# Multi-head self-attention with per-batch conditioned queries and keys, plus residual

A Trainium2 kernel in raw Bass, and a series of changes to it. Each change is traced through the code, then its result is given.

The kernel runs 32 groups, each one batch and four heads, as five engine programs ordered only by semaphores. TensorE projects q, k and v from float32r high and low parts in three products per chunk, and the sync engine's DMAs stack the parts of q and k into the slots of `Qs` and `Ks` (for one late group into `Xh` and `Xl`). A first pass of score matmuls gives row maxima on VectorE, which go back as two extra rows of the stacked q against rows of -1 in k. A second pass gives shifted scores; ScalarE writes their exponentials to `Pt` or `Pt2`, and TensorE multiplies them with `V`. GpSimd, VectorE and TensorE add up the exponentials, VectorE inverts the sums, normalises and adds value bias and residual (GpSimd finishes half of the last group), and DMAs from the sync and scalar queues store the rows.

## The inputs

The reference program's inputs, by name, type and shape:

~~~text
x: float32 [8, 512, 512]
cond_1024: float32 [8, 512]
L0_cond_Wq: float32 [512, 512]
L0_cond_bq: float32 [512]
L0_cond_Wk: float32 [512, 512]
L0_cond_bk: float32 [512]
L0_cond_Wv: float32 [512, 512]
L0_cond_bv: float32 [512]
~~~

## The kernel

This version passes the check below.

~~~python
from contextlib import ExitStack
import concourse.bass as bass
from concourse import mybir
F32 = mybir.dt.float32
F32R = mybir.dt.float32r
ALU = mybir.AluOpType
ACT = mybir.ActivationFunctionType
AXX = mybir.AxisListType.X
P = 128
B, S, D = 8, 512, 512
H, HD = 16, 32
KC = D // P
G = B * KC
NSLOT = 3
NB = 2
SLOTS = 16
SCALE = float(HD) ** -0.5
FIN = 4
HALF = S // 2
WARM, V_AHEAD, Q_LO_BEHIND, OPENING = 4, 8, 22, 25
FIRST_ORDER = ((0, 0, 6), (1, 0, 3), (0, 6, 12), (1, 3, 12))
FIRST_MAXIMA = (0, 1, 1, 1, 2, 1, 1, 1, 1, 1, 1, 1, 1, 1, 1, 1)
MAX_LEAD = 9
FIRST_PROJ = (1, 2, 3, 3, 3, 3, 3, 2, 2, 2, 2, 2, 2, 2, 2, 2)
PROJ = (1, 1, 2, 2, 3, 3, 3, 3, 3, 3, 3, 2, 2, 2, 2, 1)
VALUES_AT, TOTALS_BEHIND = 1, 1
TURN_AT = 8
V_AT, X_COND_AT, X_AT, Q_HI_AT, K_HI_AT = 6, 2, 4, 10, 16
Q_LO_AT, K_LO_AT = 11, 17
FINISH_AT = (1, 1, 1, 1)
SUMS_AT = (4, 6)
BIAS_AT = 3
EARLY = 7
MAXIMA = ((1, 1, 1, 2, 1, 0, 2, 0, 1, 1, 1, 1, 2, 1, 0, 2),
          (1, 1, 2, 1, 1, 1, 0, 2, 0, 2, 0, 2, 1, 1, 1, 1),
          (1, 2, 2, 2, 0, 2, 0, 2, 0, 1, 1, 2, 1, 1, 1, 1),
          (1, 1, 1, 1, 2, 0, 0, 1, 0, 2, 1, 1, 0, 2, 1, 1),
          (1, 0, 1, 1, 1, 1, 1, 1, 0, 1, 1, 0, 1, 0, 0, 1),
          (1, 1, 0, 1, 1, 1, 0, 1, 1, 1, 0, 0, 0, 0, 0, 0))
LATE = (("q", 28), ("k", 28), ("q", 29), ("k", 29), ("q", 30), ("k", 30), ("q", 31), ("k", 31),
        ("v", 28), ("v", 29), ("v", 30), ("v", 31))
LATE_PROJ = ((1, 0, 3, 4, 4, 3, 3, 3, 0, 4, 1, 2, 3, 1, 2, 4),
             (0, 0, 4, 0, 4, 4, 1, 5, 1, 3, 1, 3, 2, 1, 1, 1),
             (2, 1, 5, 2, 4, 3, 2, 4, 4, 0, 3, 3, 1, 2, 1, 1),
             (1, 0, 1, 2, 4, 1, 5, 3, 1, 3, 2, 1, 2, 3, 1, 1),
             (1, 2, 1, 2, 0, 0, 0, 0, 0, 0, 0, 0, 0, 0, 0, 0))
LATE_HI = ((4, 10), (15, 22), (31, 34), (39, 43))
LATE_LO = ((5, 13), (16, 24), (32, 34), (40, 47))
LATE_V = (50, 57, 67, 69)
END_VALUES_AT = ((5, 13), (15,), (3, 7))
END_TURN_AT = 5
END_SUMS_AT = 11
POOL_ADDS = 2
END_BANKS = ((1, 7, 3), (2, 12, 4))
LAST_EARLY = (0, 1)
LAST_ORDER = (0, 2, 3)
def cond_attention(nc, xT, condT, wqT, wkT, wvT, biasT, outT):
    with ExitStack() as ctx:
        def sb(name, shape, dt=F32):
            return ctx.enter_context(nc.sbuf_tensor(name, shape, dt))
        def sem(name):
            return ctx.enter_context(nc.semaphore(name))
        Qs = sb("Qs", [P, NSLOT, 4, S], F32R)
        Ks = sb("Ks", [P, NSLOT, 4, S], F32R)
        Pt = sb("Pt", [P, KC, 4, S])
        A = sb("A", [P, 4, S])
        room = nc.sbuf_base
        sb("weights", [P, 6, KC, D])
        after = room + 4 * 4 * KC * D
        Wh = nc.alloc_sbuf_tensor_at("Wh", [P, 2, KC, D], F32R, offset=room)
        Wl = nc.alloc_sbuf_tensor_at("Wl", [P, 2, KC, D], F32R, offset=room + 4 * 2 * KC * D)
        Wvh = nc.alloc_sbuf_tensor_at("Wvh", [P, KC, D], F32R, offset=after)
        Wvl = nc.alloc_sbuf_tensor_at("Wvl", [P, KC, D], F32R, offset=after + 4 * KC * D)
        Pt2 = nc.alloc_sbuf_tensor_at("Pt2", [P, KC, 4, S], F32, offset=room)
        A2 = nc.alloc_sbuf_tensor_at("A2", [P, 4, S], F32, offset=after)
        ends = nc.alloc_sbuf_tensor_at("ends", [P, 4, S], F32, offset=after + 4 * KC * D)
        Xh = sb("Xh", [P, 2, KC, S], F32R)
        Xl = sb("Xl", [P, 2, KC, S], F32R)
        V = sb("V", [P, 2, KC, D])
        xr = sb("xr", [P, 2, S])
        hi = sb("hi", [P, 2, S], F32R)
        lo = sb("lo", [P, 2, S], F32R)
        res = sb("res", [P, S])
        rr = sb("rr", [P, S])
        ot = sb("ot", [P, S])
        rc = sb("rc", [P, 16])
        mf = sb("mf", [P, 2, 16])
        mx = sb("mx", [P, 2, 32], F32R)
        mt = sb("mt", [P, 2, 32])
        ones = sb("ones", [P, HD])
        cond = sb("cond", [P, KC, B])
        cT = sb("cT", [P, KC, 32])
        sel = sb("sel", [P, 32])
        part_sums = sb("part_sums", [P, 2, 4, 16])
        bqk = sb("bqk", [P, 3, KC])
        b2 = sb("b2", [P, 2, KC])
        vb = sb("vb", [P, KC, B])
        bank = [ctx.enter_context(nc.psum_tensor(f"bank{i}", [P, 512], F32)) for i in range(8)]
        MXB = bank[0:2]
        STB = bank[2:4]
        OB = bank[4:6]
        RB = bank[6:8]
        d_c = sem("d_c")
        d_b = sem("d_b")
        d_w = [[sem(f"d_w{i}{kc}") for kc in range(KC)] for i in range(3)]
        d_x0 = [sem(f"d_x0{kc}") for kc in range(KC)]
        d_x = [sem(f"d_x{i}") for i in range(2)]
        d_st = [[sem(f"d_st{i}{qk}") for qk in range(2)] for i in range(NSLOT + 1)]
        d_mr = [sem(f"d_mr{i}") for i in range(2)]
        d_ks = sem("d_ks")
        d_res = sem("d_res")
        d_res_last = sem("d_res_last")
        d_out = sem("d_out")
        p_sel = sem("p_sel")
        p_ks = sem("p_ks")
        p_cT = sem("p_cT")
        p_w = sem("p_w")
        p_x = sem("p_x")
        p_mh = sem("p_mh")
        p_ml = sem("p_ml")
        p_a = sem("p_a")
        a_tc = sem("a_tc")
        a_w = sem("a_w")
        a_wv = sem("a_wv")
        a_x = sem("a_x")
        a_xc = sem("a_xc")
        a_hi = sem("a_hi")
        a_v = sem("a_v")
        a_e = sem("a_e")
        v_c = sem("v_c")
        v_z = sem("v_z")
        v_b2 = sem("v_b2")
        v_vb = sem("v_vb")
        v_w = sem("v_w")
        v_x = sem("v_x")
        v_lo = sem("v_lo")
        v_mx = sem("v_mx")
        v_mt = sem("v_mt")
        v_s = sem("v_s")
        v_f = sem("v_f")
        v_a = sem("v_a")
        v_mh = sem("v_mh")
        v_ml = sem("v_ml")
        a_rb = sem("a_rb")
        v_h = sem("v_h")
        p_h = sem("p_h")
        t_tc = sem("t_tc")
        t_vb = sem("t_vb")
        t_pj = sem("t_pj")
        t_vj = sem("t_vj")
        t_mx = sem("t_mx")
        t_st = sem("t_st")
        t_pv = sem("t_pv")
        t_l = sem("t_l")
        wdram = [wqT, wkT, wvT]
        wraw = [Pt[:, 0, :, :], Pt[:, 1, :, :], V[:, 1, :, :]]
        xraw = Pt[:, 3, :, :]
        turns = {}
        AHEAD = {("q", 1): STB[0], ("k", 1): STB[1]}
        def ring_bank(use):
            return AHEAD[use] if use in AHEAD else RB[turns[use] % NB]
        def freed(use):
            kind, g = use
            return {"q": (v_lo, 2 * g + 1), "k": (v_lo, 2 * g + 2), "v": (a_v, g + 1)}[kind]
        def v_bank():
            return ring_bank(("v", G - 1))
        def other_bank():
            return ring_bank(("v", G - 2))
        st_bank_of, st_bank_before, last_use = [], [], [-4, -3, -2, -1]
        for u in range(SLOTS * G):
            n = 2
            for i, slot, banks in END_BANKS:
                if u >= SLOTS * (G - 4 + i) + slot:
                    n = banks
            i = min(range(n), key=lambda i: last_use[i])
            st_bank_of.append(i)
            st_bank_before.append(last_use[i])
            last_use[i] = u
        def st_bank(u):
            return (STB + [v_bank(), MXB[1]])[st_bank_of[u]] if u >= SLOTS * (G - 3) else STB[st_bank_of[u]]
        def o_bank(g):
            return {G - 3: other_bank(), G - 2: OB[1], G - 1: OB[0]}[g] if g >= G - 3 else OB[g % 2]
        def sums_bank(g):
            return MXB[0] if g == G - 2 else o_bank(G - 3)
        def hi_part(qk, g):
            return A[:, qk, :].bitcast(F32R) if g == 1 else hi[:, qk, :]
        def lo_part(qk, g):
            return A[:, 2 + qk, :].bitcast(F32R) if g == 1 else lo[:, qk, :]
        def parts_before(g):
            return {0: None, 1: None, 2: 0}.get(g, g - 1)
        def stack_home(g):
            if g < G - 4:
                return g % NSLOT, g // NSLOT + 1
            return (NSLOT, 1) if g == G - 4 else ((g - 4) % NSLOT, (g - 4) // NSLOT + 2)
        def stack_before(g):
            return g - NSLOT if g < G - 4 else g - 4
        def stack_landed(e, qk, g):
            home, n = stack_home(g)
            e.wait_ge(d_st[home][qk], 16 * (3 * n + (n - 1 if qk == 0 else 0)))
        def stacked(qk, g):
            home, _ = stack_home(g)
            return (Xh, Xl)[qk][:, 0, :, :] if home == NSLOT else (Qs, Ks)[qk][:, home, :, :]
        def maxima_at(t, n):
            return FIRST_MAXIMA[n] if t == 0 else 1 if t < G - EARLY else MAXIMA[t - (G - EARLY)][n] if t < G - 1 else 0
        def exponentials(g):
            return Pt2 if g in (G - 3, G - 1) else Pt
        def added_up(g):
            return {G - 4: V[:, 0, :, :], G - 3: A2[:, :, :], G - 1: V[:, 0, :, :]}.get(g, A[:, :, :])
        def res_rows(g):
            i = g - (G - 4)
            return (hi, lo)[i // 2][:, i % 2, :].bitcast(F32) if i >= 0 else res[:, :]
        def out_rows(g):
            return ends[:, g - (G - 4), :] if g >= G - 4 else ot[:, :]
        def st_unit(g, kc, j):
            return SLOTS * g + 4 * kc + j + 1
        def finished(g, i):
            return FIN * g + i
        def due(t, n, at, ahead, first=0):
            g = t - at // SLOTS + ahead
            return g if n == at % SLOTS and first <= g < G else None
        def projected(t, n, at, late_at):
            for g in (t + 3, t + 2):
                if 3 <= g < G - 4 and SLOTS * (g - 3) + at == SLOTS * t + n:
                    return g
            for g, slot in enumerate(late_at, G - 4):
                if SLOTS * (G - EARLY) + slot == SLOTS * t + n:
                    return g
            return None
        def tensor_program(e):
            order = []
            def take(use):
                if use in AHEAD:
                    return ring_bank(use)
                turns[use] = len(order)
                order.append(use)
                if len(order) > NB:
                    e.wait_ge(*freed(order[-1 - NB]))
                return ring_bank(use)
            def x_wait(b, kc):
                if b == 0:
                    e.wait_ge(v_x, kc + 1)
                else:
                    e.wait_ge(p_x, KC * (b - 1) + kc + 1)
            def project_qk(qk, g, n):
                b, c = divmod(g, KC)
                kc, i = divmod(n, 3)
                use = ("qk"[qk], g)
                if n == 0:
                    take(use)
                if g == 0 and kc > 1:
                    i = (0, 2, 1)[i]
                if b == 0 and kc == 0:
                    weights_wait(qk, c, i)
                if g == 0 and qk == 0 and i < 2:
                    e.wait_ge((a_x, v_x)[i], kc + 1)
                if b >= 1 and c == 0 and qk == 0 and i == 0:
                    x_wait(b, kc)
                w, x = ((Wh, Xh), (Wh, Xl), (Wl, Xh))[i]
                m = e.matmul(ring_bank(use)[:, :], w[:, qk, c, kc * P:(kc + 1) * P], x[:, b % 2, kc, :],
                             start=(n == 0), stop=(n == 11))
                if n == 11:
                    m.then_inc(t_pj, 1)
            def weights_wait(qk, c, i):
                if i == 0:
                    e.wait_ge(a_w, 2 * c + qk + 1)
                elif i == 2 and c < 2:
                    e.wait_ge(v_w, 2 * c + qk + 1)
                elif i == 2:
                    e.wait_ge(p_w, KC + 2 * (c - 2) + qk + 1)
            def warm_up():
                e.wait_ge(v_c, 1)
                for i in range(WARM):
                    e.matmul(MXB[0][:, 0:256], res[:, 0:P], res[:, 0:256], start=True, stop=True)
            def condition():
                e.wait_ge(p_cT, 1)
                for kc in range(KC):
                    e.wait_ge(d_w[2][kc], 16)
                for kc in range(KC):
                    m = e.matmul(OB[1][32 * kc:32 * kc + 32, :], cT[:, kc, :], wraw[2][:, kc, :], start=True, stop=True)
                m.then_inc(t_tc, 1)
            def condition_sum(bk):
                e.wait_ge(p_sel, 5)
                e.wait_ge(a_tc, 1)
                for c in range(KC):
                    for j in range(4):
                        m = e.matmul(bk[32 * j:32 * j + 32, 32 + c * B:32 + (c + 1) * B],
                                     rr[:, c * P + 32 * j:c * P + 32 * j + 32], sel[:, 0:B], start=True, stop=True)
                m.then_inc(t_vb, 1)
            def project_v(g, n):
                b, c = divmod(g, KC)
                kc, i = divmod(n, 3)
                use = ("v", g)
                if n == 0:
                    take(use)
                if i == 0 and g == 0:
                    e.wait_ge(p_w, kc + 1)
                if i == 0 and c == 0:
                    x_wait(b, kc)
                x, w = ((Xh, Wvh), (Xl, Wvh), (Xh, Wvl))[i]
                m = e.matmul(ring_bank(use)[:, :], x[:, b % 2, kc, c * P:(c + 1) * P], w[:, kc, :],
                             start=(n == 0), stop=(n == 11))
                if n == 11:
                    m.then_inc(t_vj, 1)
            def project(kind, g, n):
                if kind == "v":
                    project_v(g, n)
                else:
                    project_qk("qk".index(kind), g, n)
            def maxima(u, total=None):
                g, m = divmod(u, SLOTS)
                qc, j = divmod(m, 4)
                q, k = stacked(0, g), stacked(1, g)
                if u >= 2:
                    e.wait_ge(v_mx, u - 1)
                if total is not None:
                    e.wait_ge(v_f, finished(total, 1))
                if m == 0:
                    stack_landed(e, 0, g)
                    stack_landed(e, 1, g)
                    if g < NSLOT:
                        e.wait_ge(p_ks, g + 1)
                        e.wait_ge(v_z, g + 1)
                    if g == G - 4:
                        e.wait_ge(d_ks, 48)
                e.matmul(MXB[u % 2][:, :], q[:, j, qc * P:(qc + 1) * P], k[:, j, :],
                         start=True, stop=True).then_inc(t_mx, 1)
            def scores(g, n):
                kc, j = divmod(n, 4)
                q, k = stacked(0, g), stacked(1, g)
                if n == 0:
                    e.wait_ge(d_mr[g % 2], 64 * (g // 2 + 1))
                u = SLOTS * g + n
                if st_bank_before[u] >= 0:
                    e.wait_ge(a_e, st_bank_before[u] + 1)
                elif u < 2:
                    e.wait_ge(v_lo, 3 + u)
                elif st_bank_of[u] == 2:
                    e.wait_ge(a_v, G)
                else:
                    e.wait_ge(v_mx, SLOTS * G)
                e.matmul(st_bank(u)[:, :], k[:, j, kc * P:(kc + 1) * P], q[:, j, :],
                         start=True, stop=True).then_inc(t_st, 1)
            def values(g, chunks):
                b, c = divmod(g, KC)
                if 0 in chunks:
                    if g == G - 3:
                        e.wait_ge(v_ml, 1)
                    elif g >= G - 2:
                        e.wait_ge(v_f, finished(g - 3, FIN))
                    elif g >= 2:
                        e.wait_ge(v_f, finished(g - 2, FIN))
                if g == 1 and 0 in chunks:
                    e.wait_ge(v_vb, 1)
                for kc in chunks:
                    if c == 0:
                        e.wait_ge(a_v, KC * b + kc + 1)
                    e.wait_ge(a_e, st_unit(g, kc, 3))
                    for j in range(4):
                        h = 4 * c + j
                        m = e.matmul(o_bank(g)[32 * j:32 * j + 32, :], V[:, b % 2, kc, h * HD:(h + 1) * HD],
                                     exponentials(g)[:, kc, j, :], start=(kc == 0), stop=(kc == KC - 1))
                    m.then_inc(t_pv, 1)
            def totals(g, bk):
                e.wait_ge(v_s, 2 * (g + 1))
                for j in range(4):
                    m = e.matmul(bk[32 * j:32 * j + 32, 0:16], sel[:, :], part_sums[:, g % 2, j, :],
                                 start=True, stop=True)
                m.then_inc(t_l, 1)
            def end_totals(g):
                e.wait_ge(v_mx, SLOTS * G)
                e.wait_ge(v_f, finished(g - 1, 1))
                totals(g, MXB[0])
            def last_sums(g, parts):
                for kc in parts:
                    if kc == 0:
                        if g == G - 1:
                            e.wait_ge(v_f, finished(G - 3, FIN))
                            e.wait_ge(v_a, 1)
                        else:
                            e.wait_ge(v_f, finished(G - 3, 1))
                            e.wait_ge(p_a, 3 * g + POOL_ADDS)
                    else:
                        e.wait_ge(a_e, st_unit(g, kc, 3))
                    for j in range(4):
                        m = e.matmul(sums_bank(g)[32 * j:32 * j + 32, :], ones[:, :],
                                     added_up(g)[:, j, :] if kc == 0 else exponentials(g)[:, kc, j, :],
                                     start=(kc == 0), stop=(kc == KC - 1))
                if KC - 1 in parts:
                    m.then_inc(t_l, 1)
            warm_up()
            for qk, n0, n1 in FIRST_ORDER:
                for n in range(n0, n1):
                    project_qk(qk, 0, n)
            for qk in (0, 1):
                for n in range(12):
                    project_qk(qk, 1, n)
            condition()
            first = [(k, g, n) for k, g in (("v", 0), ("v", 1), ("v", 2), ("q", 2), ("k", 2)) for n in range(12)]
            for k, g, n in first[:V_AHEAD]:
                project(k, g, n)
            done = V_AHEAD
            for u in range(OPENING):
                maxima(u)
                for k, g, n in first[done:done + 2]:
                    project(k, g, n)
                done += 2
            for k, g, n in first[done:]:
                project(k, g, n)
            u, held = OPENING, None
            for t in range(G):
                i = t - (G - 3)
                if t < G - EARLY:
                    work = [(k, t + 3, n) for k in "vqk" for n in range(12)]
                    done = 0
                elif t == G - EARLY:
                    work = [(k, g, n) for k, g in LATE for n in range(12)]
                    done = 0
                for n in range(SLOTS):
                    scores(t, n)
                    count = 0
                    if t < G - EARLY:
                        count = (PROJ if t else FIRST_PROJ)[n]
                    elif t < G - 2:
                        count = LATE_PROJ[t - (G - EARLY)][n]
                    todo = work[done:done + count]
                    done += len(todo)
                    for m in range(maxima_at(t, n)):
                        if m > 0:
                            for k, g, p in todo[:1]:
                                project(k, g, p)
                            todo = todo[1:]
                        maxima(u, held)
                        u, held = u + 1, None
                    for k, g, p in todo:
                        project(k, g, p)
                    if i < 0 and n == VALUES_AT and t >= 1:
                        values(t - 1, range(TOTALS_BEHIND))
                        if t >= 2:
                            e.wait_ge(v_mx, u - 1)
                            totals(t - 2, MXB[u % 2])
                            held = t - 2
                        values(t - 1, range(TOTALS_BEHIND, KC))
                        if t == 1:
                            condition_sum(OB[1])
                    elif i < 0:
                        pass
                    elif i == 0 and n == END_VALUES_AT[i][0]:
                        values(t - 1, (0, 1, 2, 3) if len(END_VALUES_AT[i]) == 1 else (0, 1))
                    elif n == END_VALUES_AT[i][0]:
                        values(t - 1, (0,))
                        end_totals(t - 3)
                        values(t - 1, (1, 2, 3) if len(END_VALUES_AT[i]) == 1 else (1,))
                    elif n in END_VALUES_AT[i] and t < G - 1:
                        values(t - 1, (2, 3))
                    elif n in END_VALUES_AT[i]:
                        values(t - 1, (2,))
                        end_totals(G - 3)
                        values(t - 1, (3,))
                    if t == G - 1 and n == END_SUMS_AT:
                        values(G - 1, LAST_EARLY)
                        last_sums(G - 2, (0,) + tuple(range(POOL_ADDS + 1, KC)))
            last_sums(G - 1, LAST_ORDER)
            values(G - 1, tuple(range(len(LAST_EARLY), KC)))
        def scalar_program(e):
            def w_hi(qk, c):
                e.wait_ge(d_w[qk][c], 16)
                e.activation(Wh[:, qk, c, :], wraw[qk][:, c, :], ACT.Copy).then_inc(a_w, 1)
            def wv_hi(kc):
                e.wait_ge(d_w[2][kc], 16)
                e.activation(Wvh[:, kc, :], wraw[2][:, kc, :], ACT.Copy).then_inc(a_wv, 1)
            def x0_hi(kc):
                e.wait_ge(d_x0[kc], 16)
                e.activation(Xh[:, 0, kc, :], xraw[:, kc, :], ACT.Identity, bias=cond[:, kc, 0:1]).then_inc(a_x, 1)
            def x_cond(b, kc):
                n = KC * (b - 1) + kc
                x = xr[:, n % 2, :]
                e.wait_ge(d_x[n % 2], 16 * (n // 2 + 1))
                e.activation(x, x, ACT.Identity, bias=cond[:, kc, b:b + 1]).then_inc(a_xc, 1)
            def x_hi(b, kc):
                n = KC * (b - 1) + kc
                e.wait_ge(a_xc, n + 1)
                if b >= 2 and kc == 0:
                    e.wait_ge(t_pj, 2 * KC * (b - 1))
                    e.wait_ge(t_vj, KC * (b - 1))
                e.activation(Xh[:, b % 2, kc, :], xr[:, n % 2, :], ACT.Copy).then_inc(a_x, 1)
            def copy_part():
                e.wait_ge(t_tc, 1)
                e.activation(rr[:, :], OB[1][:, :], ACT.Copy).then_inc(a_tc, 1)
            def qk_hi(qk, g):
                b, c = divmod(g, KC)
                e.wait_ge(t_pj, 2 * g + qk + 1)
                if qk == 0 and g == 0:
                    e.wait_ge(v_b2, 1)
                if (before := parts_before(g)) is not None:
                    stack_landed(e, qk, before)
                e.activation(hi_part(qk, g), ring_bank(("qk"[qk], g))[:, :], ACT.Identity,
                             bias=b2[:, qk, c:c + 1]).then_inc(a_hi, 1)
            def v_copy(g):
                b, c = divmod(g, KC)
                e.wait_ge(t_vj, g + 1)
                if b >= 2 and c == 0:
                    e.wait_ge(t_pv, KC * KC * (b - 1))
                e.activation(V[:, b % 2, c, :], ring_bank(("v", g))[:, :], ACT.Copy).then_inc(a_v, 1)
            def exps(g, n):
                kc, j = divmod(n, 4)
                u = SLOTS * g + n
                if n == 0 and g == G - 3:
                    e.wait_ge(t_pj, 2 * G)
                elif j == 0 and g >= 1 and g != G - 3:
                    before = g - 1 if g < G - 3 else g - 2
                    e.wait_ge(t_pv, KC * before + kc + 1)
                    e.wait_ge(p_a, 3 * before + max(kc, 1))
                if g == 0 and j == 3 and kc < 2:
                    e.wait_ge(p_w, KC + 3 + kc)
                e.wait_ge(t_st, u + 1)
                e.activation(exponentials(g)[:, kc, j, :], st_bank(u)[:, :], ACT.Exp, scale=SCALE).then_inc(a_e, 1)
            e.dma_start(cond[:, :, :], condT).then_inc(d_c, 16)
            e.wait_ge(v_c, 1)
            e.activation(rc[:, :], res[:, 0:16], ACT.Copy)
            e.wait_ge(d_c, 16)
            x0_hi(0)
            w_hi(0, 0)
            x0_hi(1)
            w_hi(1, 0)
            x0_hi(2)
            x0_hi(3)
            w_hi(0, 1)
            qk_hi(0, 0)
            w_hi(1, 1)
            wv_hi(0)
            qk_hi(1, 0)
            for kc in range(1, KC):
                wv_hi(kc)
            qk_hi(0, 1)
            qk_hi(1, 1)
            copy_part()
            w_hi(0, 2)
            w_hi(1, 2)
            v_copy(0)
            for kc in (0, 1):
                x_cond(1, kc)
                x_hi(1, kc)
            v_copy(1)
            w_hi(0, 3)
            w_hi(1, 3)
            v_copy(2)
            x_cond(1, 2)
            x_hi(1, 2)
            qk_hi(0, 2)
            e.wait_ge(v_mt, 1)
            rows = stacked(0, 0)[96:98, :, :].rearrange("h j (q a i) -> h (j q) a i", a=4, i=32)
            for a in (2, 3):
                e.dma_start(rows[:, :, a, :].bitcast(F32), mt[32 * a:32 * a + 32, 0, :]).then_inc(d_mr[0], 16)
            qk_hi(1, 2)
            for t in range(G):
                for n in range(SLOTS):
                    exps(t, n)
                    if (g := projected(t, n, V_AT, LATE_V)) is not None:
                        v_copy(g)
                    if (g := due(t, n, X_COND_AT, 3, 3)) is not None and g + KC < G:
                        x_cond(g // KC + 1, g % KC)
                    if (g := due(t, n, X_AT, 3, 3)) is not None and g + KC < G:
                        x_hi(g // KC + 1, g % KC)
                    if (g := projected(t, n, Q_HI_AT, [at[0] for at in LATE_HI])) is not None:
                        qk_hi(0, g)
                    if (g := projected(t, n, K_HI_AT, [at[1] for at in LATE_HI])) is not None:
                        qk_hi(1, g)
            g = G - 1
            b, c = divmod(g, KC)
            half = res_rows(g)[:, 0:HALF]
            e.wait_ge(d_res_last, 64)
            e.activation(half, half, ACT.Identity, bias=vb[:, c, b:b + 1]).then_inc(a_rb, 1)
            e.wait_ge(p_h, 1)
            e.dma_start(outT[b, c * P:(c + 1) * P, 0:HALF], out_rows(g)[:, 0:HALF]).then_inc(d_out, 16)
        def vector_program(e):
            def w_lo(qk, c):
                e.wait_ge(a_w, 2 * c + qk + 1)
                e.tensor_tensor(Wl[:, qk, c, :], wraw[qk][:, c, :], Wh[:, qk, c, :].bitcast(F32),
                                ALU.subtract).then_inc(v_w, 1)
            def x0_lo(kc):
                e.wait_ge(a_x, kc + 1)
                e.scalar_tensor_tensor(Xl[:, 0, kc, :], xraw[:, kc, :], cond[:, kc, 0:1], Xh[:, 0, kc, :].bitcast(F32),
                                       ALU.add, ALU.subtract).then_inc(v_x, 1)
            def no_maxima(sl):
                e.memset(Qs[96:128, sl, :, :].bitcast(F32), 0.0).then_inc(v_z, 1)
            def value_bias(bk):
                e.wait_ge(t_vb, 1)
                e.tensor_tensor(vb[:, :, :], bqk[:, 2, :].unsqueeze(2).to_broadcast([P, KC, B]),
                                bk[:, 32:32 + KC * B].rearrange("p (c b) -> p c b", b=B), ALU.subtract).then_inc(v_vb, 1)
            def qk_lo(qk, g):
                b, c = divmod(g, KC)
                if qk == 0 and g == 0:
                    e.wait_ge(v_b2, 1)
                e.wait_ge(a_hi, 2 * g + qk + 1)
                if (before := parts_before(g)) is not None:
                    stack_landed(e, qk, before)
                e.scalar_tensor_tensor(lo_part(qk, g), ring_bank(("qk"[qk], g))[:, :], b2[:, qk, c:c + 1],
                                       hi_part(qk, g).bitcast(F32), ALU.add, ALU.subtract).then_inc(v_lo, 1)
            def row_maxima(u):
                g, m = divmod(u, SLOTS)
                qc, j = divmod(m, 4)
                if m == 0 and g >= 2:
                    e.wait_ge(p_ml, g - 1)
                if m == 0 and g == G - 1:
                    e.wait_ge(a_v, G - 1)
                to = other_bank() if g == G - 1 else mf[:, g % 2, :]
                e.wait_ge(t_mx, u + 1)
                e.reduce_max(to[:, 4 * j + qc:4 * j + qc + 1], MXB[u % 2][:, :], AXX).then_inc(v_mx, 1)
            def last_parts():
                e.wait_ge(v_mx, SLOTS * G)
                e.wait_ge(v_mt, G - 2)
                m, g = other_bank()[:, 0:16], G - 1
                e.tensor_copy(mx[:, g % 2, 0:16], m).then_inc(v_mh, 1)
                e.wait_ge(v_mh, 1)
                e.tensor_tensor(mx[:, g % 2, 16:32], m, mx[:, g % 2, 0:16].bitcast(F32),
                                ALU.subtract).then_inc(v_ml, 1)
            def maxima_turned(g):
                if g < G - 1:
                    e.wait_ge(p_ml, g + 1)
                else:
                    e.wait_ge(v_ml, 1)
                if g >= 2:
                    e.wait_ge(d_mr[g % 2], 64 * (g // 2))
                e.transpose(mt[:, g % 2, :], mx[:, g % 2, :].bitcast(F32)).then_inc(v_mt, 1)
            def key_sums(g, i):
                if i == 0:
                    e.wait_ge(p_a, 3 * (g + 1))
                    if g >= 2:
                        e.wait_ge(t_l, g - 1)
                e.tensor_reduce(part_sums[:, g % 2, 2 * i:2 * i + 2, :].rearrange("p j n -> p (j n)"),
                                added_up(g)[:, 2 * i:2 * i + 2, :].rearrange("p j (n i) -> p (j n) i", i=32), AXX, ALU.add,
                                apply_transpose=True).then_inc(v_s, 1)
            def sums_inverted(g, bk):
                e.wait_ge(t_l, g + 1)
                if g >= 1:
                    e.wait_ge(v_f, finished(g - 1, FIN))
                e.reciprocal(rc[:, :], bk[:, 0:16]).then_inc(v_f, 1)
            def last_sums_inverted(g):
                e.wait_ge(t_l, g + 1)
                e.wait_ge(v_f, finished(g - 1, FIN))
                e.transpose(rr[:, :], sums_bank(g)[:, :]).then_inc(v_s, 1)
                e.wait_ge(v_s, g + G - 1)
                e.reciprocal(rc[:, :], rr[:, :].rearrange("p (n i) -> p n i", i=32)[:, :, 0]).then_inc(v_f, 1)
            def add_first():
                e.wait_ge(v_s, 2 * (G - 3))
                e.wait_ge(a_e, st_unit(G - 1, 1, 3))
                e.tensor_tensor(added_up(G - 1), Pt2[:, 0, :, :], Pt2[:, 1, :, :], ALU.add).then_inc(v_a, 1)
            def inverse_turned(g):
                e.wait_ge(v_f, finished(g, 1))
                e.transpose(rr[:, :].rearrange("p (n i) -> p n i", i=32),
                            rc[:, :].unsqueeze(2).to_broadcast([P, 16, 32])).then_inc(v_f, 1)
            def normalised(g):
                O = o_bank(g)
                e.wait_ge(v_f, finished(g, 2))
                e.wait_ge(t_pv, KC * (g + 1))
                e.tensor_tensor(O[:, :], O[:, :], rr[:, :], ALU.mult).then_inc(v_f, 1)
            def added(g):
                O = o_bank(g)
                b, c = divmod(g, KC)
                e.wait_ge(v_f, finished(g, 3))
                if g == 0:
                    e.wait_ge(v_vb, 1)
                if g < G - 4:
                    e.wait_ge(d_res, 16 * (g + 1))
                else:
                    e.wait_ge(d_res_last, 64)
                if 1 <= g < G - 4:
                    e.wait_ge(d_out, 16 * g)
                e.scalar_tensor_tensor(out_rows(g), O[:, :], vb[:, c, b:b + 1], res_rows(g),
                                       ALU.add, ALU.add).then_inc(v_f, 1)
            def last_finished():
                g = G - 1
                O, out = o_bank(g), out_rows(g)
                b, c = divmod(g, KC)
                e.wait_ge(v_f, finished(g, 2))
                e.wait_ge(t_pv, KC * (g + 1))
                e.tensor_tensor(out[:, 0:HALF], O[:, 0:HALF], rr[:, 0:HALF], ALU.mult).then_inc(v_h, 1)
                e.tensor_tensor(O[:, HALF:S], O[:, HALF:S], rr[:, HALF:S], ALU.mult).then_inc(v_f, 1)
                e.wait_ge(v_f, finished(g, 3))
                e.wait_ge(d_res_last, 64)
                e.scalar_tensor_tensor(out[:, HALF:S], O[:, HALF:S], vb[:, c, b:b + 1], res_rows(g)[:, HALF:S],
                                       ALU.add, ALU.add).then_inc(v_f, 1)
            e.memset(res[:, 0:256], 0.0).then_inc(v_c, 1)
            e.memset(cT[:, :, :], 0.0).then_inc(v_c, 1)
            e.memset(ones[:, :], 1.0).then_inc(v_c, 1)
            no_maxima(0)
            e.wait_ge(d_c, 16)
            x0_lo(0)
            w_lo(0, 0)
            x0_lo(1)
            w_lo(1, 0)
            x0_lo(2)
            x0_lo(3)
            e.wait_ge(d_b, 16)
            e.tensor_tensor(b2[:, :, :], bqk[:, 0:2, :], bqk[:, 0:2, :], ALU.add).then_inc(v_b2, 1)
            w_lo(0, 1)
            qk_lo(0, 0)
            w_lo(1, 1)
            qk_lo(1, 0)
            no_maxima(1)
            qk_lo(0, 1)
            no_maxima(2)
            qk_lo(1, 1)
            for u in range(OPENING):
                row_maxima(u)
                if u == SLOTS + 3:
                    maxima_turned(0)
                if u == Q_LO_BEHIND:
                    qk_lo(0, 2)
            qk_lo(1, 2)
            u = OPENING
            for t in range(G - 1):
                for n in range(SLOTS):
                    if (t, n) == (1, BIAS_AT):
                        value_bias(OB[1])
                    for _ in range(maxima_at(t, n)):
                        row_maxima(u)
                        u += 1
                    if t < G - 2 and (g := due(t, n, TURN_AT if t < G - 3 else END_TURN_AT, 1, 1)) is not None:
                        maxima_turned(g)
                    if (g := projected(t, n, Q_LO_AT, [at[0] for at in LATE_LO])) is not None:
                        qk_lo(0, g)
                    if t < G - 3 and (g := due(t, n, FINISH_AT[0], -2)) is not None:
                        sums_inverted(g, MXB[u % 2])
                    if t < G - 3 and (g := due(t, n, FINISH_AT[1], -2)) is not None:
                        inverse_turned(g)
                    if t < G - 3 and (g := due(t, n, FINISH_AT[2], -2)) is not None:
                        normalised(g)
                    if t < G - 3 and (g := due(t, n, FINISH_AT[3], -2)) is not None:
                        added(g)
                    if (g := projected(t, n, K_LO_AT, [at[1] for at in LATE_LO])) is not None:
                        qk_lo(1, g)
                    if t < G - 3 and (g := due(t, n, SUMS_AT[0], -1)) is not None:
                        key_sums(g, 0)
                    if t < G - 3 and (g := due(t, n, SUMS_AT[1], -1)) is not None:
                        key_sums(g, 1)
            def finish(g):
                sums_inverted(g, MXB[0])
                inverse_turned(g)
                normalised(g)
                added(g)
            last_parts()
            maxima_turned(G - 1)
            key_sums(G - 4, 0)
            key_sums(G - 4, 1)
            finish(G - 5)
            key_sums(G - 3, 0)
            key_sums(G - 3, 1)
            finish(G - 4)
            finish(G - 3)
            add_first()
            last_sums_inverted(G - 2)
            inverse_turned(G - 2)
            normalised(G - 2)
            added(G - 2)
            last_sums_inverted(G - 1)
            inverse_turned(G - 1)
            last_finished()
        def pool_program(e):
            def w_lo(c):
                for qk in (0, 1):
                    e.wait_ge(a_w, 2 * c + qk + 1)
                    e.tensor_tensor(Wl[:, qk, c, :], wraw[qk][:, c, :], Wh[:, qk, c, :].bitcast(F32),
                                    ALU.subtract).then_inc(p_w, 1)
            def x_lo(b, kc):
                n = KC * (b - 1) + kc
                e.wait_ge(a_x, KC + n + 1)
                e.tensor_tensor(Xl[:, b % 2, kc, :], xr[:, n % 2, :], Xh[:, b % 2, kc, :].bitcast(F32),
                                ALU.subtract).then_inc(p_x, 1)
            def parts(g):
                e.wait_ge(v_mx, SLOTS * (g + 1))
                if g >= 2:
                    e.wait_ge(v_mt, g - 1)
                e.tensor_copy(mx[:, g % 2, 0:16], mf[:, g % 2, :]).then_inc(p_mh, 1)
                e.wait_ge(p_mh, g + 1)
                e.tensor_tensor(mx[:, g % 2, 16:32], mf[:, g % 2, :], mx[:, g % 2, 0:16].bitcast(F32),
                                ALU.subtract).then_inc(p_ml, 1)
            def add(g, kc):
                if kc == 1 and g == 0:
                    for qk in (0, 1):
                        e.wait_ge(d_st[1][qk], 16 * 3)
                if kc == 1 and g == G - 4:
                    e.wait_ge(t_pv, KC * (G - KC))
                elif kc == 1 and g == G - 3:
                    e.wait_ge(t_vj, G)
                elif kc == 1 and g == G - 2:
                    e.wait_ge(v_s, 2 * (G - 4))
                elif kc == 1 and g >= 1:
                    e.wait_ge(v_s, 2 * g)
                if kc > 1:
                    e.wait_ge(p_a, 3 * g + kc - 1)
                e.wait_ge(a_e, st_unit(g, kc, 3))
                sums, ex = added_up(g), exponentials(g)
                e.tensor_tensor(sums, ex[:, 0, :, :] if kc == 1 else sums, ex[:, kc, :, :], ALU.add).then_inc(p_a, 1)
            e.memset(sel[:, :], 0.0).then_inc(p_sel, 1)
            for j in range(4):
                e.wait_ge(p_sel, j + 1)
                e.affine_select(out=sel[:, :], in_=sel[:, :], compare_op=ALU.not_equal, fill=1.0, base=-32 * j,
                                pattern=[[-1, 32]], channel_multiplier=1).then_inc(p_sel, 1)
            e.wait_ge(p_sel, 5)
            for sl in range(NSLOT):
                e.memset(Ks[96:128, sl, :, :].bitcast(F32), -1.0).then_inc(p_ks, 1)
            e.wait_ge(p_ks, NSLOT)
            e.wait_ge(d_c, 16)
            e.wait_ge(v_c, 2)
            e.tensor_copy(cT[:, :, 0:B], cond[:, :, :]).then_inc(p_cT, 1)
            for kc in range(KC):
                e.wait_ge(a_wv, kc + 1)
                e.tensor_tensor(Wvl[:, kc, :], wraw[2][:, kc, :], Wvh[:, kc, :].bitcast(F32),
                                ALU.subtract).then_inc(p_w, 1)
            w_lo(2)
            x_lo(1, 0)
            x_lo(1, 1)
            parts(0)
            w_lo(3)
            x_lo(1, 2)
            for t in range(G - 3):
                if t >= 1:
                    add(t - 1, 3)
                b, kc = divmod(t + 3, KC)
                if b + 1 < B:
                    x_lo(b + 1, kc)
                parts(t + 1)
                add(t, 1)
                add(t, 2)
            parts(G - 2)
            add(G - 4, 3)
            add(G - 3, 1)
            add(G - 3, 2)
            add(G - 3, 3)
            for kc in range(1, POOL_ADDS + 1):
                add(G - 2, kc)
            half = out_rows(G - 1)[:, 0:HALF]
            e.wait_ge(a_rb, 1)
            e.wait_ge(v_h, 1)
            e.tensor_tensor(half, half, res_rows(G - 1)[:, 0:HALF], ALU.add).then_inc(p_h, 1)
        def sync_program(e):
            def w(i, n):
                e.dma_start(wraw[i][:, n, :], wdram[i][n]).then_inc(d_w[i][n], 16)
            def load_x0(kc):
                e.dma_start(xraw[:, kc, :], xT[0, kc * P:(kc + 1) * P, :]).then_inc(d_x0[kc], 16)
            def stack(qk, g):
                sl, _ = stack_home(g)
                dst = stacked(qk, g)
                if g >= NSLOT and g != G - 4 and qk == 0:
                    e.wait_ge(t_st, SLOTS * (stack_before(g) + 1))
                if g >= NSLOT and g != G - 4 and qk == 0:
                    e.dma_start(dst[96:98, :, :].bitcast(F32),
                                dst[98:100, :, :].bitcast(F32)).then_inc(d_st[sl][qk], 16)
                e.wait_ge(a_hi, 2 * g + qk + 1)
                for r in ((0, 1), (0, 2))[qk]:
                    e.dma_start(dst[r:96:3, :, :].bitcast(F32),
                                hi_part(qk, g).bitcast(F32)).then_inc(d_st[sl][qk], 16)
                e.wait_ge(v_lo, 2 * g + qk + 1)
                r = (2, 1)[qk]
                e.dma_start(dst[r:96:3, :, :].bitcast(F32),
                            lo_part(qk, g).bitcast(F32)).then_inc(d_st[sl][qk], 16)
            def maxima_rows(g):
                if g >= NSLOT and g != G - 4:
                    e.wait_ge(t_st, SLOTS * (stack_before(g) + 1))
                e.wait_ge(v_mt, g + 1)
                rows = stacked(0, g)[96:98, :, :].rearrange("h j (q a i) -> h (j q) a i", a=4, i=32)
                for a in range(4 if g > 0 else 2):
                    e.dma_start(rows[:, :, a, :].bitcast(F32),
                                mt[32 * a:32 * a + 32, g % 2, :]).then_inc(d_mr[g % 2], 16)
            def load_x(b, kc):
                n = KC * (b - 1) + kc
                if n >= 2:
                    e.wait_ge(p_x, n - 1)
                e.dma_start(xr[:, n % 2, :], xT[b, kc * P:(kc + 1) * P, :]).then_inc(d_x[n % 2], 16)
            def load_res(g):
                b, c = divmod(g, KC)
                if g >= G - 4:
                    for qk in (0, 1):
                        stack_landed(e, qk, G - 1)
                elif g >= 1:
                    e.wait_ge(v_f, finished(g - 1, FIN))
                e.dma_start(res_rows(g), xT[b, c * P:(c + 1) * P, :]).then_inc(d_res if g < G - 4 else d_res_last, 16)
            def store(g):
                b, c = divmod(g, KC)
                e.wait_ge(v_f, finished(g, FIN))
                e.dma_start(outT[b, c * P:(c + 1) * P, :], out_rows(g)).then_inc(d_out, 16)
            load_x0(0)
            w(0, 0)
            load_x0(1)
            w(1, 0)
            load_x0(2)
            load_x0(3)
            e.dma_start(bqk[:, :, :], biasT).then_inc(d_b, 16)
            w(0, 1)
            w(1, 1)
            for n in range(KC):
                w(2, n)
            stack(0, 0)
            stack(1, 0)
            w(0, 2)
            w(1, 2)
            load_x(1, 0)
            load_x(1, 1)
            stack(0, 1)
            stack(1, 1)
            w(0, 3)
            w(1, 3)
            load_x(1, 2)
            load_x(1, 3)
            maxima_rows(0)
            stack(0, 2)
            stack(1, 2)
            for t in range(G - 3):
                b, kc = divmod(t + 3, KC)
                if b + 1 < B and t >= 1:
                    load_x(b + 1, kc)
                if t >= 2:
                    load_res(t - 2)
                if 1 <= t <= G - EARLY:
                    stack(0, t + 2)
                    stack(1, t + 2)
                if t >= 2:
                    store(t - 2)
                if t == G - EARLY:
                    e.wait_ge(t_pj, 2 * (G - KC))
                    e.wait_ge(t_vj, G - KC)
                    e.dma_start(Xl[96:128, 0, :, :].bitcast(F32), Ks[96:128, 0, :, :].bitcast(F32)).then_inc(d_ks, 16)
                    e.dma_start(Xh[98:128, 0, :, :].bitcast(F32), Qs[98:128, 0, :, :].bitcast(F32)).then_inc(d_ks, 16)
                    e.dma_start(Xh[96:98, 0, :, :].bitcast(F32), Qs[98:100, 0, :, :].bitcast(F32)).then_inc(d_ks, 16)
                if t >= G - EARLY:
                    stack(0, t + 3)
                    if t > G - EARLY:
                        stack(1, t + 3)
                maxima_rows(t + 1)
                if t == G - EARLY:
                    stack(1, t + 3)
            load_res(G - 5)
            maxima_rows(G - 2)
            for g in range(G - 4, G):
                load_res(g)
            maxima_rows(G - 1)
            for g in range(G - 5, G - 1):
                store(g)
            g = G - 1
            b, c = divmod(g, KC)
            e.wait_ge(v_f, finished(g, FIN))
            e.dma_start(outT[b, c * P:(c + 1) * P, HALF:S], out_rows(g)[:, HALF:S]).then_inc(d_out, 16)
            e.wait_ge(d_out, 16 * (G + 1))
        block = ctx.enter_context(nc.Block())
        @block.tensor
        def _(e):
            tensor_program(e)
        @block.scalar
        def _(e):
            scalar_program(e)
        @block.vector
        def _(e):
            vector_program(e)
        @block.gpsimd
        def _(e):
            pool_program(e)
        @block.sync
        def _(e):
            sync_program(e)
def kernel(x, cond_1024, L0_cond_Wq, L0_cond_bq, L0_cond_Wk, L0_cond_bk, L0_cond_Wv, L0_cond_bv):
    import numpy as np
    import concourse.bacc as bacc
    from concourse.bass_utils import run_bass_kernel_spmd
    def rows(a):
        return np.ascontiguousarray(np.asarray(a))
    def heads_inner(a):
        a = np.asarray(a)
        return a.reshape(KC, 4, HD, -1).transpose(0, 2, 1, 3).reshape(a.shape)
    def chunks(a):
        return a.reshape(KC, P, KC, P).transpose(2, 1, 0, 3).reshape(KC, P, D)
    biases = [heads_inner(L0_cond_bq), heads_inner(L0_cond_bk), np.asarray(L0_cond_bv)]
    arrays = {
        "xT": rows(np.asarray(x).transpose(0, 2, 1)),
        "condT": rows(np.asarray(cond_1024).T.reshape(KC, P, B).transpose(1, 0, 2)),
        "wqT": rows(chunks(heads_inner(L0_cond_Wq).T)),
        "wkT": rows(chunks(heads_inner(L0_cond_Wk).T)),
        "wvT": rows(np.asarray(L0_cond_Wv).T.reshape(KC, P, D)),
        "biasT": rows(np.stack([np.asarray(v).reshape(KC, P).T for v in biases], axis=1)),
    }
    nc = bacc.Bacc("TRN2", target_bir_lowering=False, num_devices=1)
    args = [nc.dram_tensor(n, a.shape, mybir.dt.from_np(a.dtype), kind="ExternalInput").ap()
            for n, a in arrays.items()]
    out = nc.dram_tensor("outT", (B, D, S), F32, kind="ExternalOutput").ap()
    cond_attention(nc, *args, out)
    r = run_bass_kernel_spmd(nc, [arrays], core_ids=[0])
    return np.ascontiguousarray(r.results[0]["outT"].transpose(0, 2, 1))
~~~

## The check

Each version is built for the chip and then run in the instruction-level simulator with its race detector on. The run must end, and the outputs must be finite and agree with the reference within bounds. A version can fail by a data race (a PSUM bank conflict among them), a semaphore race, a deadlock, NaN or inf, wrong values, a read of memory that it has not written, or a refusal by the build. The simulator fills memory that was never written with NaN and refuses most reads of bytes that still belong to an earlier tile.

## Change 1, to the kernel above

~~~diff
--- before.py
+++ after.py
@@ -18,7 +18,8 @@
 FIN = 4
 HALF = S // 2
 WARM, V_AHEAD, Q_LO_BEHIND, OPENING = 4, 8, 22, 25
-FIRST_ORDER = ((0, 0, 6), (1, 0, 3), (0, 6, 12), (1, 3, 12))
+FIRST_ORDER = ((0, 0, 3), (1, 0, 3), (0, 3, 6), (1, 3, 6), (0, 6, 9), (1, 6, 9), (0, 9, 12), (1, 9, 12))
+FRONT = 2 * P
 FIRST_MAXIMA = (0, 1, 1, 1, 2, 1, 1, 1, 1, 1, 1, 1, 1, 1, 1, 1)
 MAX_LEAD = 9
 FIRST_PROJ = (1, 2, 3, 3, 3, 3, 3, 2, 2, 2, 2, 2, 2, 2, 2, 2)
@@ -103,6 +104,7 @@
         d_c = sem("d_c")
         d_b = sem("d_b")
         d_w = [[sem(f"d_w{i}{kc}") for kc in range(KC)] for i in range(3)]
+        d_wf = [sem(f"d_wf{i}") for i in range(2)]
         d_x0 = [sem(f"d_x0{kc}") for kc in range(KC)]
         d_x = [sem(f"d_x{i}") for i in range(2)]
         d_st = [[sem(f"d_st{i}{qk}") for qk in range(2)] for i in range(NSLOT + 1)]
@@ -122,6 +124,7 @@
         a_tc = sem("a_tc")
         a_w = sem("a_w")
         a_wv = sem("a_wv")
+        a_wf = sem("a_wf")
         a_x = sem("a_x")
         a_xc = sem("a_xc")
         a_hi = sem("a_hi")
@@ -133,6 +136,7 @@
         v_vb = sem("v_vb")
         v_w = sem("v_w")
         v_x = sem("v_x")
+        v_wf = sem("v_wf")
         v_lo = sem("v_lo")
         v_mx = sem("v_mx")
         v_mt = sem("v_mt")
@@ -247,9 +251,11 @@
                 use = ("qk"[qk], g)
                 if n == 0:
                     take(use)
-                if g == 0 and kc > 1:
+                if g == 0 and kc > 0:
                     i = (0, 2, 1)[i]
-                if b == 0 and kc == 0:
+                if g == 0 and kc == 0 and i != 1:
+                    e.wait_ge((a_wf, None, v_wf)[i], qk + 1)
+                if (g == 0 and kc == 2) or (b == 0 and c > 0 and kc == 0):
                     weights_wait(qk, c, i)
                 if g == 0 and qk == 0 and i < 2:
                     e.wait_ge((a_x, v_x)[i], kc + 1)
@@ -462,9 +468,13 @@
             last_sums(G - 1, LAST_ORDER)
             values(G - 1, tuple(range(len(LAST_EARLY), KC)))
         def scalar_program(e):
+            def front_hi(qk):
+                e.wait_ge(d_wf[qk], 16)
+                e.activation(Wh[:, qk, 0, 0:FRONT], wraw[qk][:, 0, 0:FRONT], ACT.Copy).then_inc(a_wf, 1)
             def w_hi(qk, c):
+                n = FRONT if c == 0 else 0
                 e.wait_ge(d_w[qk][c], 16)
-                e.activation(Wh[:, qk, c, :], wraw[qk][:, c, :], ACT.Copy).then_inc(a_w, 1)
+                e.activation(Wh[:, qk, c, n:D], wraw[qk][:, c, n:D], ACT.Copy).then_inc(a_w, 1)
             def wv_hi(kc):
                 e.wait_ge(d_w[2][kc], 16)
                 e.activation(Wvh[:, kc, :], wraw[2][:, kc, :], ACT.Copy).then_inc(a_wv, 1)
@@ -519,10 +529,12 @@
             e.activation(rc[:, :], res[:, 0:16], ACT.Copy)
             e.wait_ge(d_c, 16)
             x0_hi(0)
+            front_hi(0)
+            front_hi(1)
+            x0_hi(1)
+            x0_hi(2)
             w_hi(0, 0)
-            x0_hi(1)
             w_hi(1, 0)
-            x0_hi(2)
             x0_hi(3)
             w_hi(0, 1)
             qk_hi(0, 0)
@@ -573,9 +585,14 @@
             e.wait_ge(p_h, 1)
             e.dma_start(outT[b, c * P:(c + 1) * P, 0:HALF], out_rows(g)[:, 0:HALF]).then_inc(d_out, 16)
         def vector_program(e):
+            def front_lo(qk):
+                e.wait_ge(a_wf, qk + 1)
+                e.tensor_tensor(Wl[:, qk, 0, 0:FRONT], wraw[qk][:, 0, 0:FRONT], Wh[:, qk, 0, 0:FRONT].bitcast(F32),
+                                ALU.subtract).then_inc(v_wf, 1)
             def w_lo(qk, c):
+                n = FRONT if c == 0 else 0
                 e.wait_ge(a_w, 2 * c + qk + 1)
-                e.tensor_tensor(Wl[:, qk, c, :], wraw[qk][:, c, :], Wh[:, qk, c, :].bitcast(F32),
+                e.tensor_tensor(Wl[:, qk, c, n:D], wraw[qk][:, c, n:D], Wh[:, qk, c, n:D].bitcast(F32),
                                 ALU.subtract).then_inc(v_w, 1)
             def x0_lo(kc):
                 e.wait_ge(a_x, kc + 1)
@@ -686,10 +703,12 @@
             no_maxima(0)
             e.wait_ge(d_c, 16)
             x0_lo(0)
+            front_lo(0)
+            front_lo(1)
+            x0_lo(1)
+            x0_lo(2)
             w_lo(0, 0)
-            x0_lo(1)
             w_lo(1, 0)
-            x0_lo(2)
             x0_lo(3)
             e.wait_ge(d_b, 16)
             e.tensor_tensor(b2[:, :, :], bqk[:, 0:2, :], bqk[:, 0:2, :], ALU.add).then_inc(v_b2, 1)
@@ -837,6 +856,10 @@
         def sync_program(e):
             def w(i, n):
                 e.dma_start(wraw[i][:, n, :], wdram[i][n]).then_inc(d_w[i][n], 16)
+            def front(i):
+                e.dma_start(wraw[i][:, 0, 0:FRONT], wdram[i][0][:, 0:FRONT]).then_inc(d_wf[i], 16)
+            def rest(i):
+                e.dma_start(wraw[i][:, 0, FRONT:D], wdram[i][0][:, FRONT:D]).then_inc(d_w[i][0], 16)
             def load_x0(kc):
                 e.dma_start(xraw[:, kc, :], xT[0, kc * P:(kc + 1) * P, :]).then_inc(d_x0[kc], 16)
             def stack(qk, g):
@@ -881,10 +904,12 @@
                 e.wait_ge(v_f, finished(g, FIN))
                 e.dma_start(outT[b, c * P:(c + 1) * P, :], out_rows(g)).then_inc(d_out, 16)
             load_x0(0)
-            w(0, 0)
+            front(0)
+            front(1)
             load_x0(1)
-            w(1, 0)
             load_x0(2)
+            rest(0)
+            rest(1)
             load_x0(3)
             e.dma_start(bqk[:, :, :], biasT).then_inc(d_b, 16)
             w(0, 1)
~~~

The change splits the first q and k weight chunks into a front of `FRONT` columns and a rest, each with its own loads, rounding and semaphores, and interleaves the first two projections. Two things are to be checked: whether the waits in `project_qk` cover every column of `Wh` and `Wl` read for group 0, and whether the k matmuls read `Xh` and `Xl` only after waits made for q.

For `g == 0` the columns read are `kc * P:(kc + 1) * P`, so `kc` 0 and 1 lie in 0 to 255, which is `FRONT`, and `kc` 2 and 3 in 256 to 511. `front_hi(qk)` raises `a_wf` and `front_lo(qk)` raises `v_wf`, first for q and then for k. At `kc == 0` the matmuls wait for `qk + 1` of each before touching `Wh` and `Wl`. At `kc == 2`, `weights_wait` asks `a_w` and `v_w` for `qk + 1`, raised by `w_hi(qk, 0)` and `w_lo(qk, 0)` after the other 256 columns. Every column is covered.

`FIRST_ORDER` puts q's three matmuls of a chunk before k's three, and q waits for `kc + 1` on `a_x` and `v_x`. The Trainium skill's page "TensorE: Matmul & The Clock Gate" has matmuls start in program order, so those waits hold for k too.

The first wait on `t_pj` is in `qk_hi(0, 0)`. On ScalarE both fronts, `w_hi(1, 0)` and `x0_hi(3)` stand before it, and on VectorE both fronts, `w_lo(1, 0)` and `x0_lo(3)` stand before `qk_lo(0, 0)`, so k's matmuls ahead of q's last close no circle.

Verdict: it passes the check.

Result: the version passed the check.

## Change 2, to the kernel above

~~~diff
--- before.py
+++ after.py
@@ -62,7 +62,7 @@
             return ctx.enter_context(nc.semaphore(name))
         Qs = sb("Qs", [P, NSLOT, 4, S], F32R)
         Ks = sb("Ks", [P, NSLOT, 4, S], F32R)
-        Pt = sb("Pt", [P, KC, 4, S])
+        Pt = sb("Pt", [P, 6, 4, S])
         A = sb("A", [P, 4, S])
         room = nc.sbuf_base
         sb("weights", [P, 6, KC, D])
~~~

The change gives `Pt` six chunks of four rows of `S` values instead of `KC` chunks, and leaves every other declaration and the `bacc.Bacc` call as they were. Two things are to be checked: whether the tensors placed at offsets from `room` and `after` still lie inside the `weights` allocation, and whether all SBUF tensors together fit in a partition beside the default DMA scratch.

`room = nc.sbuf_base` is taken after `A`, so it moves up by 16,384 bytes with the longer `Pt`, and `weights` starts there with 6 x 4 x 512 x 4 = 49,152 bytes. `Pt2` covers the first 32,768 and ends at `after`; `A2` and `Wvh` take the next 8,192; `ends` and `Wvl` start at 40,960 and stop at 49,152. The placed tensors stay inside.

In the order of the `sb` calls, `Qs`, `Ks` and `Pt` take 98,304 bytes, `A` 8,192, `weights` 49,152, `Xh`, `Xl` and `V` 49,152, and `xr` 4,096: 208,896 before `hi`. The `bacc.Bacc` call names no scratch size. The Trainium skill's page "SBUF — State Buffer" leaves about 208 KiB, 212,992 bytes, beside the 16 KiB scratch.

`hi` comes next, and its 4,096 bytes would need the last byte of 208 KiB: the room gives out there if anything more is kept back, and at `lo` if nothing is. `lo` needs 4,096 more and `res` to `vb` 8,464, so the total is 225,552, which is more than 12,500 too many. The build cannot place the tensors.

Verdict: the build refuses it.

Result: the version was refused by the build.

~~~text
AssertionError: ran out of SBUF while allocating tensor hi (dt.float32r[128, 2, 512]); need 4096B, have 3936B (base=225408, top=229344)
  line 985, in kernel: cond_attention(nc, *args, out)
  line 81, in cond_attention: hi = sb("hi", [P, 2, S], F32R)
  line 60, in sb: return ctx.enter_context(nc.sbuf_tensor(name, shape, dt))
~~~

## Change 3, to the kernel above

~~~diff
--- before.py
+++ after.py
@@ -18,7 +18,8 @@
 FIN = 4
 HALF = S // 2
 WARM, V_AHEAD, Q_LO_BEHIND, OPENING = 4, 8, 22, 25
-FIRST_ORDER = ((0, 0, 6), (1, 0, 3), (0, 6, 12), (1, 3, 12))
+FIRST_ORDER = ((0, 0, 3), (1, 0, 3), (0, 3, 6), (1, 3, 6), (0, 6, 9), (1, 6, 9), (0, 9, 12), (1, 9, 12))
+FRONT = 2 * P
 FIRST_MAXIMA = (0, 1, 1, 1, 2, 1, 1, 1, 1, 1, 1, 1, 1, 1, 1, 1)
 MAX_LEAD = 9
 FIRST_PROJ = (1, 2, 3, 3, 3, 3, 3, 2, 2, 2, 2, 2, 2, 2, 2, 2)
@@ -122,6 +123,7 @@
         a_tc = sem("a_tc")
         a_w = sem("a_w")
         a_wv = sem("a_wv")
+        a_wf = sem("a_wf")
         a_x = sem("a_x")
         a_xc = sem("a_xc")
         a_hi = sem("a_hi")
@@ -133,6 +135,7 @@
         v_vb = sem("v_vb")
         v_w = sem("v_w")
         v_x = sem("v_x")
+        v_wf = sem("v_wf")
         v_lo = sem("v_lo")
         v_mx = sem("v_mx")
         v_mt = sem("v_mt")
@@ -573,9 +576,14 @@
             e.wait_ge(p_h, 1)
             e.dma_start(outT[b, c * P:(c + 1) * P, 0:HALF], out_rows(g)[:, 0:HALF]).then_inc(d_out, 16)
         def vector_program(e):
+            def front_lo(qk):
+                e.wait_ge(a_wf, qk + 1)
+                e.tensor_tensor(Wl[:, qk, 0, 0:FRONT], wraw[qk][:, 0, 0:FRONT], Wh[:, qk, 0, 0:FRONT].bitcast(F32),
+                                ALU.subtract).then_inc(v_wf, 1)
             def w_lo(qk, c):
+                n = FRONT if c == 0 else 0
                 e.wait_ge(a_w, 2 * c + qk + 1)
-                e.tensor_tensor(Wl[:, qk, c, :], wraw[qk][:, c, :], Wh[:, qk, c, :].bitcast(F32),
+                e.tensor_tensor(Wl[:, qk, c, n:D], wraw[qk][:, c, n:D], Wh[:, qk, c, n:D].bitcast(F32),
                                 ALU.subtract).then_inc(v_w, 1)
             def x0_lo(kc):
                 e.wait_ge(a_x, kc + 1)
~~~

The change reorders `FIRST_ORDER` into interleaved groups of three matmuls, adds `FRONT`, `a_wf`, `v_wf` and a function `front_lo`, and starts `w_lo` at column `FRONT` for `c == 0`. Two things are to be checked: whether the waits in `project_qk` cover its operands in the new order, and whether every column of `Wl[:, qk, 0, :]` that it reads has been written.

`FIRST_ORDER` now runs q and k of group 0 by turns, three matmuls per chunk. At `kc == 0`, `weights_wait` asks `a_w` and `v_w` for `qk + 1`, and q's matmuls ask `a_x` and `v_x` for `kc + 1` before k's of the same chunk. `w_hi` still fills all 512 columns of `Wh`. `q` and `k` accumulate in separate banks, `RB[0]` and `RB[1]`. The order of the waits holds.

For `c == 0`, `w_lo` now has `n = FRONT`, 256, so `w_lo(0, 0)` writes `Wl[:, 0, 0, 256:512]` and raises `v_w` to 1. Columns 0 to 255 belong to `front_lo`, which `vector_program` defines, while its sequence goes `x0_lo(0)`, `w_lo(0, 0)`, `x0_lo(1)`, `w_lo(1, 0)` without calling it.

q's third matmul has `n` 2, so `kc` 0 and `i` 2. Its wait on `v_w` for 1 is met by the other half, and it reads `Wl[:, 0, 0, 0:128]`. Nothing has written those columns, so the matmul takes in uninitialised memory.

Verdict: it reads memory that it has not written, or goes out of bounds.

Result: the version read memory that it had not written, or went out of bounds.

~~~text
RuntimeError: Attempt to read data for sbuf tensor Wl_50 (id: 12) accessed memory that's uninitialized
~~~
